# Weight-preparation turns over four PSUM banks, with the bias sums rearranged across engines

A Trainium2 kernel in raw Bass, reviewed for correctness before it was run.

## The reference

~~~python
import numpy as np
import jax
import jax.numpy as jnp
def _softmax(x, axis=-1):
    return jax.nn.softmax(x, axis=axis)
def _gelu(x):
    return jax.nn.gelu(x, approximate=True)
def _silu(x):
    return jax.nn.silu(x)
def _sigmoid(x):
    return jax.nn.sigmoid(x)
def _layernorm(x, axis=-1, eps=1e-05):
    m = jnp.mean(x, axis=axis, keepdims=True)
    v = jnp.var(x, axis=axis, keepdims=True)
    return (x - m) / jnp.sqrt(v + eps)
def _scatter_add(tgt, idx, src, axis=0):
    return tgt.at[idx].add(src)
def _segment_sum(src, seg, n):
    return jax.ops.segment_sum(src, seg, n)
kernel_name = 'mk_sandwich_d1_jaxref_r2_a587f1'
def setup_inputs(seed: int=0):
    np.random.seed(seed)
    _w = jnp.asarray
    def _L0_attn_setup():
        import jax, jax.numpy as jnp
        import numpy as np
        D_MODEL = 512
        STATE_DIM = 512
        LN_EPS = 1e-05
        def _layernorm(x, w, b):
            mu = jnp.mean(x, axis=-1, keepdims=True)
            var = jnp.mean(jnp.square(x - mu), axis=-1, keepdims=True)
            return (x - mu) * jax.lax.rsqrt(var + LN_EPS) * w + b
        def _diag_scan(alpha, u):
            def combine(e1, e2):
                a1, b1 = e1
                a2, b2 = e2
                return (a2 * a1, a2 * b1 + b2)
            _, h = jax.lax.associative_scan(combine, (alpha, u), axis=1)
            return h
        key = jax.random.key(seed)
        ks = jax.random.split(key, 8)
        x = jax.random.normal(ks[0], (4, 2048, D_MODEL), dtype=jnp.float32)
        W_alpha_w = jax.random.normal(ks[1], (STATE_DIM, D_MODEL), dtype=jnp.float32) * 0.01
        W_alpha_b = jnp.full((STATE_DIM,), 2.0, dtype=jnp.float32)
        W_B_w = jax.random.normal(ks[2], (STATE_DIM, D_MODEL), dtype=jnp.float32) * 0.02
        W_B_b = jnp.zeros((STATE_DIM,), dtype=jnp.float32)
        W_C_w = jax.random.normal(ks[3], (D_MODEL, STATE_DIM), dtype=jnp.float32) * 0.02
        W_C_b = jnp.zeros((D_MODEL,), dtype=jnp.float32)
        D_param = jax.random.normal(ks[4], (D_MODEL,), dtype=jnp.float32) * 0.01
        ln_w = jnp.ones((D_MODEL,), dtype=jnp.float32)
        ln_b = jnp.zeros((D_MODEL,), dtype=jnp.float32)
        return {'x': x, 'W_alpha_w': W_alpha_w, 'W_alpha_b': W_alpha_b, 'W_B_w': W_B_w, 'W_B_b': W_B_b, 'W_C_w': W_C_w, 'W_C_b': W_C_b, 'D_param': D_param, 'ln_w': ln_w, 'ln_b': ln_b}
    _L0_attn_in = _L0_attn_setup()
    def _L0_ffn_setup():
        import jax, jax.numpy as jnp
        import numpy as np
        IN_FEATURES = 512
        ACT_BITS = 4
        def _hadamard(size: int) -> np.ndarray:
            h = np.array([[1.0]], dtype=np.float64)
            while h.shape[0] < size:
                h = np.block([[h, h], [h, -h]])
            return (h / np.sqrt(size)).astype(np.float32)
        def _quantize_activations(x, bits=ACT_BITS):
            pos = 2 ** (bits - 1) - 1
            neg = 2 ** (bits - 1)
            scale = jnp.clip(jnp.max(jnp.abs(jax.lax.stop_gradient(x)), axis=-1, keepdims=True), 1e-05) / pos
            q = jnp.clip(jnp.round(x / scale), -neg, pos) * scale
            return x + jax.lax.stop_gradient(q - x)
        def _ternary_quantize_ste(w):
            scale = jnp.clip(jnp.mean(jnp.abs(jax.lax.stop_gradient(w)), axis=1, keepdims=True), 1e-05)
            n = w / scale
            tern = jnp.where(n > 0.5, 1.0, jnp.where(n < -0.5, -1.0, 0.0))
            q = tern * scale
            return w + jax.lax.stop_gradient(q - w)
        key = jax.random.key(seed)
        k1, k2 = jax.random.split(key)
        x = jax.random.normal(k1, (8, 4096, IN_FEATURES), dtype=jnp.float32)
        bound = 1.0 / np.sqrt(IN_FEATURES)
        weight = jax.random.uniform(k2, (512, IN_FEATURES), dtype=jnp.float32, minval=-bound, maxval=bound)
        return {'x': x, 'weight': weight}
    _L0_ffn_in = _L0_ffn_setup()
    _d = {'L0_attn_x': _L0_attn_in['x'], 'L0_attn_W_alpha_w': _L0_attn_in['W_alpha_w'], 'L0_attn_W_alpha_b': _L0_attn_in['W_alpha_b'], 'L0_attn_W_B_w': _L0_attn_in['W_B_w'], 'L0_attn_W_B_b': _L0_attn_in['W_B_b'], 'L0_attn_W_C_w': _L0_attn_in['W_C_w'], 'L0_attn_W_C_b': _L0_attn_in['W_C_b'], 'L0_attn_D_param': _L0_attn_in['D_param'], 'L0_attn_ln_w': _L0_attn_in['ln_w'], 'L0_attn_ln_b': _L0_attn_in['ln_b'], 'L0_ffn_weight': _L0_ffn_in['weight']}
    _x0 = _d['L0_attn_x']
    _d['L0_attn_x'] = jax.random.normal(jax.random.fold_in(jax.random.key(seed), 1), (2, 8192, 512), dtype=_x0.dtype)
    del _x0
    return _d
def reference(L0_attn_x, L0_attn_W_alpha_w, L0_attn_W_alpha_b, L0_attn_W_B_w, L0_attn_W_B_b, L0_attn_W_C_w, L0_attn_W_C_b, L0_attn_D_param, L0_attn_ln_w, L0_attn_ln_b, L0_ffn_weight):
    def _L0_attn_ref(x, W_alpha_w, W_alpha_b, W_B_w, W_B_b, W_C_w, W_C_b, D_param, ln_w, ln_b):
        import jax, jax.numpy as jnp
        import numpy as np
        D_MODEL = 512
        STATE_DIM = 512
        LN_EPS = 1e-05
        def _layernorm(x, w, b):
            mu = jnp.mean(x, axis=-1, keepdims=True)
            var = jnp.mean(jnp.square(x - mu), axis=-1, keepdims=True)
            return (x - mu) * jax.lax.rsqrt(var + LN_EPS) * w + b
        def _diag_scan(alpha, u):
            def combine(e1, e2):
                a1, b1 = e1
                a2, b2 = e2
                return (a2 * a1, a2 * b1 + b2)
            _, h = jax.lax.associative_scan(combine, (alpha, u), axis=1)
            return h
        residual = x
        xn = _layernorm(x, ln_w, ln_b)
        alpha = jax.nn.sigmoid(jnp.einsum('btd,nd->btn', xn, W_alpha_w) + W_alpha_b)
        u = jnp.einsum('btd,nd->btn', xn, W_B_w) + W_B_b
        h_all = _diag_scan(alpha, u)
        y = jnp.einsum('btn,dn->btd', h_all, W_C_w) + W_C_b + D_param * residual
        return y
    def _L0_ffn_ref(x, weight):
        import jax, jax.numpy as jnp
        import numpy as np
        IN_FEATURES = 512
        ACT_BITS = 4
        def _hadamard(size: int) -> np.ndarray:
            h = np.array([[1.0]], dtype=np.float64)
            while h.shape[0] < size:
                h = np.block([[h, h], [h, -h]])
            return (h / np.sqrt(size)).astype(np.float32)
        def _quantize_activations(x, bits=ACT_BITS):
            pos = 2 ** (bits - 1) - 1
            neg = 2 ** (bits - 1)
            scale = jnp.clip(jnp.max(jnp.abs(jax.lax.stop_gradient(x)), axis=-1, keepdims=True), 1e-05) / pos
            q = jnp.clip(jnp.round(x / scale), -neg, pos) * scale
            return x + jax.lax.stop_gradient(q - x)
        def _ternary_quantize_ste(w):
            scale = jnp.clip(jnp.mean(jnp.abs(jax.lax.stop_gradient(w)), axis=1, keepdims=True), 1e-05)
            n = w / scale
            tern = jnp.where(n > 0.5, 1.0, jnp.where(n < -0.5, -1.0, 0.0))
            q = tern * scale
            return w + jax.lax.stop_gradient(q - w)
        H = jnp.asarray(_hadamard(IN_FEATURES))
        xh = x @ H
        xq = _quantize_activations(xh)
        wq = _ternary_quantize_ste(weight)
        return jnp.einsum('bsi,oi->bso', xq, wq)
    x = L0_attn_x
    x = x + _layernorm(_L0_attn_ref(_layernorm(x, axis=-1), L0_attn_W_alpha_w, L0_attn_W_alpha_b, L0_attn_W_B_w, L0_attn_W_B_b, L0_attn_W_C_w, L0_attn_W_C_b, L0_attn_D_param, L0_attn_ln_w, L0_attn_ln_b), axis=-1)
    x = x + _layernorm(_L0_ffn_ref(_layernorm(x, axis=-1), L0_ffn_weight), axis=-1)
    return x
_drawn_inputs = setup_inputs
def setup_inputs(seed=0):
    import zlib
    import numpy as np
    out = dict(_drawn_inputs(seed))
    spreads = {'L0_attn_W_alpha_b': (2.0, 0.2),
     'L0_attn_W_B_b': (0.0, 0.1),
     'L0_attn_W_C_b': (0.0, 0.1),
     'L0_attn_ln_w': (1.0, 0.2),
     'L0_attn_ln_b': (0.0, 0.1)}
    factors = {}
    for name, (base, spread) in spreads.items():
        noise = np.random.default_rng([zlib.crc32(name.encode()), seed]).standard_normal(out[name].shape)
        drawn = base * np.exp(spread * noise) if base else spread * noise
        out[name] = jnp.asarray(drawn.astype(out[name].dtype))
    for name, factor in factors.items():
        out[name] = (out[name] * factor).astype(out[name].dtype)
    return out
~~~

## The kernel before

This version passed the check below.

Parts that the change does not touch are left out, as marked.

~~~python
from contextlib import ExitStack
import numpy as np
import concourse.bass as bass
from concourse import mybir
ALU = mybir.AluOpType
ACT = mybir.ActivationFunctionType
F32 = mybir.dt.float32
F16 = mybir.dt.float16
AX_X = mybir.AxisListType.X
RMAX = bass.bass_isa.ReduceOp.max
P = 128
EPS = 1e-5
ROUND = 1.5 * 2.0 ** 23
TINY = 1e-30
W_TOP = 2.0 ** 14
N_SCALE = 2.0 ** 11
Z_SCALE = 2.0 ** 10
H_TOP = 2.0 ** 15
LAG_N = 1
LAG_T1 = 2
LAG_D = 4
LAG_AU = 5
LAG_SPLIT = 6
LAG_Y = 9
LAG_Z = 10
LAG_Q = 11
LAG_F = 12
ROUND_BEATS = 16
def gated_scan_ternary_block(nc, x, Wa, ba, WB, bB, WC, bC, D, lw, lb, FW, ident, signs, out):
    B, T, DM = x.shape
    C = DM // P
    G = 4
    TILES = B * T // P
    GT = G * P
    assert B == 2 and C == 4 and DM == 512 and T % (2 * GT) == 0 and C == G
    assert TILES % ROUND_BEATS == 0
    SQ = float(np.sqrt(DM))
    HAD = float(np.float32(1.0 / np.sqrt(DM)))
    XS, DXS, OS, SS = ROUND_BEATS, 8, 4, 16
    with ExitStack() as ctx:
        def sb(name, shape, dt=F32):
            return ctx.enter_context(nc.sbuf_tensor(name, shape, dt))
        def bank(name):
            return ctx.enter_context(nc.psum_tensor(name, [P, DM], F32))
        def sem(name):
            return ctx.enter_context(nc.semaphore(name))
        WaT = sb("WaT", [P, 2, C, DM], F16)
        WBT = sb("WBT", [P, 2, C, DM], F16)
        WCT = sb("WCT", [P, 2, C, DM], F16)
# ... lines 50 to 98 left out
        qi = sb("qi", [P, SS, 1])
        Wa_raw, WB_raw = hf[:, 0, :, :], hf[:, 1, :, :]
        Wa_l, WB_l = xt[:, XS - 2 * C:XS - C, :], xt[:, XS - C:XS, :]
        WC_raw = sb("WC_raw", [P, C, DM])
        FW_raw = sb("FW_raw", [P, C, DM])
        WC_s = WB_l
        lwb = ob[:, 0, :]
        lbb = ob[:, 1, :]
        junk = ob[:, 3, :]
        cols = sb("cols", [P, 24, C])
        (ba_c, bB_c, baw, bBw, bap, bBp, rmA, rmB, wiA, wiB, saA, saB, ssq, nrm, ab, sig, isig,
         su, bu, asum, sc, hp, hn, swc) = [cols[:, n, :] for n in range(24)]
        one = sb("one", [P, 8])
        top, gtop, ginv, Gp = [one[:, n:n + 1] for n in range(4)]
        TA, TB, AL, UU, YY, XH, FF, TS = [bank(n) for n in ("TA", "TB", "AL", "UU", "YY", "XH", "FF", "TS")]
        turns = (TS, FF)
        TQ = TS[:, 0:DM // 2].bitcast(F16)
        x_loaded = [sem(f"x_loaded{n}") for n in range(XS)]
        stored = [sem(f"stored{n}") for n in range(OS)]
        wa_loaded = [sem(f"wa_loaded{j}") for j in range(C)]
        wb_loaded = [sem(f"wb_loaded{j}") for j in range(C)]
        (lw_loaded, ident_loaded, row_loaded, d_loaded, wc_loaded, fw_loaded, memset_done,
         prep_v, wl_done, w_scaled, w_turned, w_hi, w_lo, wlb_done, sums_done, norms_done, top_done, wc_hi,
         bnx_done, aggx_done, tx_done, powx_done, nbx_done, r1_done, er_done, gr_done, n1_done,
         T1_done, hi1_done, lo1_done, AL_done, U_done, sig_done, uev_done, scan_done,
# ... lines 124 to 127 left out
         nbf_done, fin_done, final_done) = [sem(n) for n in (
            "lw_loaded", "ident_loaded", "row_loaded", "d_loaded", "wc_loaded", "fw_loaded", "memset_done",
            "prep_v", "wl_done", "w_scaled", "w_turned", "w_hi", "w_lo", "wlb_done", "sums_done", "norms_done", "top_done", "wc_hi",
            "bnx_done", "aggx_done", "tx_done", "powx_done", "nbx_done", "r1_done", "er_done", "gr_done", "n1_done",
            "T1_done", "hi1_done", "lo1_done", "AL_done", "U_done", "sig_done", "uev_done", "scan_done",
# ... lines 133 to 136 left out
            "nbf_done", "fin_done", "final_done")]
        def wait(eng, s, count):
            if not isinstance(count, int) or count > 0:
                eng.wait_ge(s, count)
        def live(k0, tile):
            return not isinstance(k0, int) or 0 <= k0 + tile < TILES
        def steps_at(steps, k0, s):
            if isinstance(k0, int) and k0 == 0 and s in steps:
                for part in steps[s]:
                    part()
        def beats(eng, beat, last=LAG_F + 1):
            for s in range(ROUND_BEATS):
                beat(0, s)
            with eng.Fori(ROUND_BEATS, TILES - ROUND_BEATS + 1, ROUND_BEATS) as k0:
                for s in range(ROUND_BEATS):
                    beat(k0, s)
            for s in range(last):
                beat(TILES, s)
        def rows(k0, n):
            half = n // (2 * G)
            return (n // G) % 2, k0 * (P // 2) + half * GT + (n % G) * P
        block = ctx.enter_context(nc.Block())
        SUMS_A, SQUARES, SUMS_B, MAGNITUDES = C, 2 * C, 3 * C, 4 * C
        ready = {}
        @block.vector
        def _(dve):
            count = [0]
            def step(ins):
                count[0] += 1
                ins.then_inc(prep_v, 1)
                dve.wait_ge(prep_v, count[0])
            def top_of_rows(first, W_l, rm, blocks):
                for j in blocks:
                    dve.wait_ge(wl_done, first + j + 1)
                    step(nc.vector.tensor_reduce(rm[:, j:j + 1], W_l[:, j, :], AX_X, ALU.max,
                                                 apply_absolute_value=True))
            def row_scales(rm, wi, sa, name):
                step(nc.vector.tensor_scalar(rm, rm, TINY, None, ALU.max))
                step(nc.vector.reciprocal(wi, rm))
                step(nc.vector.tensor_scalar(wi, wi, W_TOP, None, ALU.mult))
                ready[name] = count[0]
                step(nc.vector.tensor_scalar(sa, rm, 1.0 / W_TOP, 1.0 / N_SCALE, ALU.mult, ALU.mult))
            def whole_bias(sums, badd, b_in, b_out, name):
                dve.wait_ge(row_loaded, 3 * 16)
                dve.wait_ge(sums_done, sums)
                step(nc.vector.tensor_tensor(b_out, badd, b_in, ALU.add))
                ready[name] = count[0]
            def low_parts(first, WT):
                for j in range(C):
                    dve.wait_ge(w_hi, first + j + 1)
                    nc.vector.tensor_tensor(WT[:, 1, :, j * P:(j + 1) * P],
                                            turns[j % 2][:, :].rearrange("p (c n) -> p c n", c=C),
                                            WT[:, 0, :, j * P:(j + 1) * P], ALU.subtract).then_inc(w_lo, 1)
            def state_scales():
                step(nc.vector.tensor_scalar(ab, bBp, -1.0, None, ALU.mult))
                step(nc.vector.tensor_tensor(ab, ab, bBp, ALU.max))
                dve.wait_ge(norms_done, 1)
                step(nc.vector.tensor_tensor(nrm, nrm, rmB, ALU.mult))
                step(nc.vector.scalar_tensor_tensor(out=sig, in0=nrm, scalar=SQ * 1.001, in1=ab,
                                                    op0=ALU.mult, op1=ALU.add))
                step(nc.vector.tensor_scalar(sig, sig, T / H_TOP, TINY, ALU.mult, ALU.max))
                ready["sig"] = count[0]
                step(nc.vector.reciprocal(isig, sig))
                step(nc.vector.tensor_tensor(su, saB, isig, ALU.mult))
                step(nc.vector.tensor_tensor(bu, bBp, isig, ALU.mult))
                ready["su"] = count[0]
            def wc_scale():
                dve.wait_ge(w_hi, 3 * C)
                step(nc.vector.tensor_reduce(top, WC_s.rearrange("p c d -> p (c d)"), AX_X, ALU.max,
                                             apply_absolute_value=True))
                ready["top"] = count[0]
                dve.wait_ge(top_done, 1)
                step(nc.vector.tensor_scalar(gtop, gtop, TINY, None, ALU.max))
                step(nc.vector.reciprocal(ginv, gtop))
                step(nc.vector.tensor_scalar(ginv, ginv, W_TOP, None, ALU.mult))
                step(nc.vector.tensor_scalar(Gp, gtop, 1.0 / W_TOP, None, ALU.mult))
                ready["ginv"] = count[0]
            def wc_low():
                dve.wait_ge(wc_hi, 1)
                step(nc.vector.scalar_tensor_tensor(out=WCT[:, 1, :, :].rearrange("p c d -> p (c d)"),
                                                    in0=WC_s.rearrange("p c d -> p (c d)"), scalar=ginv,
                                                    in1=WCT[:, 0, :, :].rearrange("p c d -> p (c d)"),
                                                    op0=ALU.mult, op1=ALU.subtract))
                ready["WC"] = count[0]
            def tern_scales():
                dve.wait_ge(sums_done, MAGNITUDES)
                step(nc.vector.tensor_scalar(sc, asum, 1.0 / DM, 1e-5, ALU.mult, ALU.max))
                step(nc.vector.tensor_scalar(hp, sc, 0.5, None, ALU.mult))
                step(nc.vector.tensor_scalar(hn, sc, -0.5, None, ALU.mult))
                step(nc.vector.tensor_scalar(swc, sc, HAD / Z_SCALE, None, ALU.mult))
            def tern(j):
                step(nc.vector.tensor_scalar(junk, FW_raw[:, j, :], hn[:, j:j + 1], None, ALU.is_lt))
                step(nc.vector.scalar_tensor_tensor(out=FW_raw[:, j, :], in0=FW_raw[:, j, :], scalar=hp[:, j:j + 1],
                                                    in1=junk, op0=ALU.is_gt, op1=ALU.subtract))
                ready["tern", j] = count[0]
            def diagonal():
                for j in range(C):
                    step(nc.vector.tensor_scalar(swbc[:, j * P:(j + 1) * P], I128[:, :], swc[:, j:j + 1],
                                                 None, ALU.mult))
                ready["diag"] = count[0]
            front = {2: [lambda: top_of_rows(0, Wa_l, rmA, range(C)), lambda: row_scales(rmA, wiA, saA, "A")],
                     3: [lambda: top_of_rows(C, WB_l, rmB, range(2))],
                     4: [lambda: top_of_rows(C, WB_l, rmB, range(2, C)), lambda: row_scales(rmB, wiB, saB, "B")],
                     6: [lambda: whole_bias(SUMS_B, bBw, bB_c, bBp, "bB"), state_scales]}
            during = {3: [lambda: low_parts(0, WaT)],
                      5: [lambda: low_parts(C, WBT), lambda: whole_bias(SUMS_A, baw, ba_c, bap, "ba")],
                      7: [wc_scale], 8: [wc_low],
                      9: [tern_scales, lambda: tern(0)],
                      10: [lambda: tern(1), lambda: tern(2)],
                      11: [lambda: tern(3), diagonal]}
            def low_of_rows(k0, t):
                if live(k0, t):
                    par, i = (t // G) % 2, t % G
                    wait(dve, hi1_done, k0 + t + 1)
                    nc.vector.scalar_tensor_tensor(
# ... lines 252 to 254 left out
            def beat(k0, s):
                y, z, p, f, a = s - LAG_Y, s - LAG_Z, s - LAG_Q, s - LAG_F, s - LAG_SPLIT
                m, d = s - LAG_N, s - LAG_D
                filling = isinstance(k0, int) and k0 == 0 and s < LAG_AU
                sx, sm, sy, sz, sp_, sf = s % SS, m % SS, y % SS, z % SS, p % SS, f % SS
                sfy = s % SS
                steps_at(front, k0, s)
                if live(k0, a):
                    par, j = (a // G) % 2, a % G
# ... lines 264 to 267 left out
                    start = hf[:, par, j, GT - 1:GT]
                    if isinstance(k0, int) and k0 + a < 2 * G:
                        start = 0.0
                    else:
                        wait(dve, scan_done, k0 + a - 2 * G + 1)
                    nc.vector.tensor_tensor_scan(hf[:, par, j, :], al[:, a % 2, :], UU[:, :], start,
                                                 ALU.mult, ALU.add).then_inc(scan_done, 1)
                if live(k0, z):
                    wait(dve, powz_done, k0 + z + 1)
# ... lines 277 to 298 left out
                if live(k0, m):
# ... lines 300 to 302 left out
                    nc.vector.tensor_scalar(ve_x[:, sm, 1:2], mv_x[:, sm, 1:2], EPS, None,
                                            ALU.add).then_inc(tx_done, 1)
                steps_at(during, k0, s)
                if live(k0, f):
# ... lines 307 to 310 left out
                if live(k0, y):
# ... lines 312 to 315 left out
                    nc.vector.scalar_tensor_tensor(out=yb[:, y % 2, :], in0=YY[:, :], scalar=gr[:, sy, :],
                                                   in1=dx[:, y % DXS, :], op0=ALU.mult,
                                                   op1=ALU.add).then_inc(yev_done, 1)
                if live(k0, f):
                    nc.vector.bn_aggr(mv_f[:, sf, :], st_f[:, sf, :]).then_inc(aggf_done, 1)
# ... lines 321 to 323 left out
                if live(k0, f):
                    wait(dve, aggf_done, k0 + f + 1)
                    nc.vector.tensor_scalar(ve_fy[:, sfy, 0:1], mv_f[:, sf, 1:2], EPS, None, ALU.add).then_inc(tf_done, 1)
                if live(k0, m):
                    wait(dve, powx_done, k0 + m + 1)
# ... lines 329 to 342 left out
                if live(k0, y):
                    wait(dve, aggy_done, k0 + y + 1)
                    nc.vector.tensor_tensor(ve_fy[:, sfy, 1:2], mv_y[:, sy, 1:2], er[:, sy, :],
                                            ALU.add).then_inc(ty_done, 1)
                if filling:
                    low_of_rows(k0, s - LAG_T1)
                if live(k0, d):
# ... lines 350 to 353 left out
                    nc.vector.scalar_tensor_tensor(out=dx[:, d % DXS, :], in0=bCb[:, :], scalar=r1[:, d % SS, :],
                                                   in1=dx[:, d % DXS, :], op0=ALU.mult,
                                                   op1=ALU.add).then_inc(db_done, 1)
                if live(k0, f):
                    wait(dve, powfy_done, k0 + y + 1)
# ... lines 359 to 364 left out
                if live(k0, z):
                    wait(dve, hi2_done, k0 + z + 1)
                    nc.vector.scalar_tensor_tensor(out=zT[:, z % 2, 1, :], in0=TB[:, :], scalar=Z_SCALE,
                                                   in1=zT[:, z % 2, 0, :], op0=ALU.mult,
                                                   op1=ALU.subtract).then_inc(lo2_done, 1)
                if live(k0, y):
                    wait(dve, powfy_done, k0 + y + 1)
                    nc.vector.scalar_tensor_tensor(out=xt[:, y % XS, :], in0=yb[:, y % 2, :], scalar=rs_fy[:, sfy, 1:2],
                                                   in1=xt[:, y % XS, :], op0=ALU.mult,
                                                   op1=ALU.add).then_inc(x1_done, 1)
                    wait(dve, x1_done, k0 + y + 1)
                    nc.vector.bn_stats(st_z[:, sy, :], xt[:, y % XS, :]).then_inc(bnz_done, 1)
# ... lines 377 to 385 left out
                if live(k0, y):
                    wait(dve, aggz_done, k0 + y + 1)
                    nc.vector.tensor_scalar(ve_z[:, sy, :], mv_z[:, sy, 1:2], EPS, None, ALU.add).then_inc(tz_done, 1)
            beats(dve, beat)
        @block.tensor
        def _(pe):
            def turn(n):
                j = n % C
                if n < 2 * C:
                    pe.wait_ge(w_scaled, n + 1)
                elif n < 3 * C:
                    pe.wait_ge(wc_loaded, 2 * 16)
                else:
                    pe.wait_ge(prep_v, ready["tern", j])
                if n >= 2:
                    pe.wait_ge(w_lo if n - 2 < 2 * C else w_hi, n - 1)
                for c in range(C):
                    if n < 2 * C:
                        src = (Wa_l, WB_l)[n // C][:, j, c * P:(c + 1) * P]
                    elif n < 3 * C:
                        src = WC_raw[:, c, j * P:(j + 1) * P]
                    else:
                        src = FW_raw[:, j, c * P:(c + 1) * P]
                    last = nc.tensor.transpose(turns[n % 2][:, c * P:(c + 1) * P], src, I128[:, :])
                last.then_inc(w_turned, 1)
            def row_turn():
                pe.wait_ge(prep_v, ready["diag"])
                pe.wait_ge(w_hi, 4 * C - 1)
                for j in range(C):
                    last = nc.tensor.matmul(TS[:, j * P:(j + 1) * P], ones[:, :], swbc[:, j * P:(j + 1) * P],
                                            start=True, stop=True)
                last.then_inc(w_turned, 1)
            def turns_of(a, b):
                for n in range(a, b):
                    turn(n)
            def last_turns():
                turns_of(3 * C + 1, 4 * C)
                row_turn()
            pe.wait_ge(ident_loaded, 16)
            pe.wait_ge(memset_done, 4)
            after_T1 = {3: [lambda: turns_of(0, C)], 4: [lambda: turns_of(C, C + 2)], 5: [lambda: turns_of(C + 2, 2 * C)],
                        6: [lambda: turns_of(2 * C, 2 * C + 2)], 7: [lambda: turns_of(2 * C + 2, 3 * C)],
                        9: [lambda: pe.wait_ge(prep_v, ready["WC"])],
                        10: [lambda: turn(3 * C)]}
            after_Y = {11: [last_turns]}
            def project(bk, WT, a, i_par, done):
                for p, (wh, nh) in enumerate(((0, 0), (1, 0), (0, 1))):
                    for c in range(C):
                        last = nc.tensor.matmul(bk[:, :], WT[:, wh, c, (a % G) * P:(a % G + 1) * P],
                                                nT[:, i_par, nh, c, :], start=p == 0 and c == 0,
                                                stop=p == 2 and c == C - 1)
                last.then_inc(done, 1)
            def project_states(k0, n):
                if live(k0, n):
                    par, i = (n // G) % 2, n % G
                    wait(pe, yev_done, k0 + n)
                    for c in range(C):
                        if i == 0:
                            wait(pe, hlo_done, k0 + n + c + 1)
                        for hh, wh in ((0, 0), (0, 1), (1, 0)):
                            last = nc.tensor.matmul(YY[:, :], hT[:, par, hh, c, i * P:(i + 1) * P], WCT[:, wh, c, :],
                                                    start=c == 0 and hh == wh == 0, stop=c == C - 1 and hh == 1)
                    last.then_inc(Y_done, 1)
            def beat(k0, s):
                n = s - LAG_T1
                if live(k0, n):
                    wait(pe, n1_done, k0 + n + 1)
                    wait(pe, lo1_done, k0 + n)
                    for c in range(C):
                        last = nc.tensor.transpose(TA[:, c * P:(c + 1) * P], n1[:, n % 2, c * P:(c + 1) * P], I128[:, :])
                    last.then_inc(T1_done, 1)
                steps_at(after_T1, k0, s)
                n = s - LAG_F
                if live(k0, n):
                    wait(pe, qT_done, k0 + n + 1)
                    wait(pe, fev_done, k0 + n)
                    for c in range(C):
                        last = nc.tensor.matmul(FF[:, :], qT[:, n % 2, c * P:(c + 1) * P], ternT[:, c, :],
                                                start=c == 0, stop=c == C - 1)
                    last.then_inc(F_done, 1)
                draining = isinstance(k0, int) and k0 == TILES and s >= LAG_AU
                if not draining or s == LAG_AU:
                    project_states(k0, s - LAG_Y)
                steps_at(after_Y, k0, s)
                a = s - LAG_AU
                if live(k0, a):
                    if a % G == 0:
                        wait(pe, lo1_done, k0 + a + G)
                    wait(pe, sig_done, k0 + a)
                    project(AL, WaT, a, (a // G) % 2, AL_done)
                n = s - LAG_Q
                if live(k0, n):
                    if isinstance(k0, int) and k0 + n == 0:
                        pe.wait_ge(w_hi, 4 * C + 2)
                    wait(pe, q16_done, k0 + n + 1)
                    wait(pe, qT_done, k0 + n)
                    for c in range(C):
                        last = nc.tensor.transpose(TQ[:, c * P:(c + 1) * P], q16[:, n % 2, c * P:(c + 1) * P], I16[:, :])
                    last.then_inc(T3_done, 1)
                n = s - LAG_Z
                if live(k0, n):
                    wait(pe, bf2_done, k0 + n + 1)
                    wait(pe, lo2_done, k0 + n)
                    for c in range(C):
                        last = nc.tensor.transpose(TB[:, c * P:(c + 1) * P], w2[:, n % 2, c * P:(c + 1) * P], I128[:, :])
                    last.then_inc(T2_done, 1)
                if live(k0, a):
                    wait(pe, scan_done, k0 + a)
                    project(UU, WBT, a, (a // G) % 2, U_done)
                if draining:
                    project_states(k0, s + 1 - LAG_Y)
                if live(k0, n):
                    wait(pe, lo2_done, k0 + n + 1)
                    wait(pe, q_done, k0 + n)
                    for c in range(C):
                        for hl in range(2):
                            last = nc.tensor.matmul(XH[:, c * P:(c + 1) * P], zT[:, n % 2, hl, c * P:(c + 1) * P],
                                                    S128[:, :], start=hl == 0, stop=hl == 1)
                    last.then_inc(XH_done, 1)
            beats(pe, beat)
        @block.scalar
        def _(act):
            def scale_rows(name, W_l, wi):
                act.wait_ge(prep_v, ready[name])
                for j in range(C):
                    nc.scalar.activation(W_l[:, j, :], W_l[:, j, :], ACT.Copy,
                                         scale=wi[:, j:j + 1]).then_inc(w_scaled, 1)
            summed = [0]
            def row_sums(func, W_b, sums, blocks, scale=1.0):
                for j in blocks:
                    if summed[0]:
                        act.wait_ge(sums_done, summed[0])
                    nc.scalar.activation(YY[:, :], W_b[:, j, :], func, scale=scale,
                                         accum_out=sums[:, j:j + 1]).then_inc(sums_done, 1)
                    summed[0] += 1
            def bias_sums_A(*blocks):
                act.wait_ge(wlb_done, blocks[-1] + 1)
                row_sums(ACT.Copy, Wa_raw, baw, blocks)
            def bias_sums_B():
                act.wait_ge(wlb_done, 2 * C)
                row_sums(ACT.Copy, WB_raw, bBw, range(C))
            def squares():
                act.wait_ge(w_scaled, 2 * C)
                row_sums(ACT.Square, WB_l, ssq, range(C), 1.0 / W_TOP)
            def magnitudes(*blocks):
                act.wait_ge(fw_loaded, 2 * 16)
                row_sums(ACT.Abs, FW_raw, asum, blocks)
            def high_parts(first, WT):
                for j in range(C):
                    act.wait_ge(w_turned, first + j + 1)
                    nc.scalar.activation(WT[:, 0, :, j * P:(j + 1) * P],
                                         turns[j % 2][:, :].rearrange("p (c n) -> p c n", c=C),
                                         ACT.Copy).then_inc(w_hi, 1)
            def state_scaled(a, b):
                act.wait_ge(prep_v, ready["sig"])
                for j in range(a, b):
                    act.wait_ge(w_turned, 2 * C + j + 1)
                    nc.scalar.activation(WC_s[:, j, :], turns[j % 2][:, :], ACT.Copy,
                                         scale=sig[:, j:j + 1]).then_inc(w_hi, 1)
            def wc_high():
                act.wait_ge(prep_v, ready["ginv"])
                nc.scalar.activation(WCT[:, 0, :, :].rearrange("p c d -> p (c d)"),
                                     WC_s.rearrange("p c d -> p (c d)"), ACT.Copy, scale=ginv).then_inc(wc_hi, 1)
            def tern_out(a, b):
                for j in range(a, b):
                    act.wait_ge(w_turned, 3 * C + j + 1)
                    nc.scalar.activation(ternT[:, :, j * P:(j + 1) * P],
                                         turns[j % 2][:, :].rearrange("p (c n) -> p c n", c=C),
                                         ACT.Copy).then_inc(w_hi, 1)
            def last_out():
                tern_out(1, C)
                act.wait_ge(w_turned, 4 * C + 1)
                nc.scalar.activation(swbc[:, :], TS[:, :], ACT.Copy).then_inc(w_hi, 1)
                nc.scalar.activation(I16[:, :], I128[:, :], ACT.Copy).then_inc(w_hi, 1)
            act.preload_act_table(ACT.Sigmoid)
            front = {4: [lambda: bias_sums_A(0, 1)], 5: [lambda: bias_sums_A(2, 3)],
                     6: [lambda: act.wait_ge(prep_v, ready["su"])]}
            after_hi1 = {2: [lambda: scale_rows("A", Wa_l, wiA)], 3: [lambda: high_parts(0, WaT)],
                         4: [lambda: scale_rows("B", WB_l, wiB)],
                         5: [lambda: high_parts(C, WBT), squares, bias_sums_B, lambda: act.wait_ge(prep_v, ready["ba"])],
                         6: [lambda: state_scaled(0, 2)], 7: [lambda: state_scaled(2, C)],
                         8: [wc_high], 10: [lambda: tern_out(0, 1)]}
            after_z = {11: [last_out]}
            before_n1 = {6: [lambda: magnitudes(0, 1)], 7: [lambda: magnitudes(2, 3)]}
            def beat(k0, s):
                steps_at(front, k0, s)
                a = s - LAG_SPLIT
                if live(k0, a):
                    j = a % G
                    wait(act, U_done, k0 + a + 1)
                    nc.scalar.activation(UU[:, :], UU[:, :], ACT.Identity, bias=bu[:, j:j + 1],
                                         scale=su[:, j:j + 1]).then_inc(uev_done, 1)
                n = s - LAG_T1
                if live(k0, n):
# ... lines 580 to 583 left out
                    nc.scalar.activation(nT[:, par, 0, :, i * P:(i + 1) * P], TA[:, :].rearrange("p (c t) -> p c t", c=C),
                                         ACT.Copy, scale=N_SCALE).then_inc(hi1_done, 1)
                steps_at(after_hi1, k0, s)
                if live(k0, a):
                    par, j = (a // G) % 2, a % G
                    wait(act, scan_done, k0 + a + 1)
                    if j == 0:
                        wait(act, Y_done, k0 + a - G)
                    nc.scalar.activation(hT[:, par, 0, j, :], hf[:, par, j, :], ACT.Copy).then_inc(hhi_done, 1)
                n = s - LAG_Z
                if live(k0, n):
# ... lines 595 to 619 left out
                if live(k0, n):
                    wait(act, T3_done, k0 + n + 1)
                    wait(act, F_done, k0 + n - 1)
                    nc.scalar.activation(qT[:, n % 2, :], TQ[:, :], ACT.Copy).then_inc(qT_done, 1)
                n = s - LAG_Z
                if live(k0, n):
                    wait(act, T2_done, k0 + n + 1)
                    wait(act, XH_done, k0 + n - 1)
                    nc.scalar.activation(zT[:, n % 2, 0, :], TB[:, :], ACT.Copy, scale=Z_SCALE).then_inc(hi2_done, 1)
                n = s - LAG_F
                if live(k0, n):
# ... lines 631 to 649 left out
        def _(pool):
# ... lines 651 to 655 left out
            def products(loaded, W_raw, W_l):
                pool.wait_ge(lw_loaded, 16)
                for j in range(C):
                    pool.wait_ge(loaded[j], 16)
                    nc.gpsimd.tensor_tensor(W_l[:, j, :], W_raw[:, j, :], lwb, ALU.mult).then_inc(wl_done, 1)
            def bias_products(W_raw):
                pool.wait_ge(row_loaded, 3 * 16)
                for j in range(C):
                    nc.gpsimd.tensor_tensor(W_raw[:, j, :], W_raw[:, j, :], lbb, ALU.mult).then_inc(wlb_done, 1)
            def norms():
                pool.wait_ge(sums_done, SQUARES)
                nc.gpsimd.tensor_tensor(nrm, ssq, pw[:, 1:2].broadcast_to([P, C]), ALU.pow).then_inc(norms_done, 1)
            def common_top():
                pool.wait_ge(prep_v, ready["top"])
                pool.partition_all_reduce(gtop, top, P, RMAX).then_inc(top_done, 1)
            front = {2: [lambda: products(wa_loaded, Wa_raw, Wa_l), lambda: pool.wait_ge(d_loaded, 16)],
                     3: [lambda: products(wb_loaded, WB_raw, WB_l)],
                     4: [lambda: bias_products(Wa_raw)], 5: [lambda: bias_products(WB_raw)],
                     6: [norms], 12: [lambda: pool.wait_ge(w_hi, 4 * C + 2)]}
            after_powx = {7: [common_top]}
            def halves(ap, stage):
                if stage == 1:
                    return ap[:, 0:DM // 2], ap[:, DM // 2:DM]
                v = ap.rearrange("p (g h b) -> p g h b", g=2, h=2)
                return v[:, :, 0, :], v[:, :, 1, :]
            def beat(k0, s):
                y, z, f, a = s - LAG_Y, s - LAG_Z, s - LAG_F, s - LAG_SPLIT
                steps_at(front, k0, s)
                if live(k0, a):
                    par, j = (a // G) % 2, a % G
# ... lines 686 to 688 left out
                if live(k0, z):
                    wait(pool, z_done, k0 + z + 1)
                    wait(pool, bf2_done, k0 + z)
                    (a0, a1), (o0, o1) = halves(zb[:, z % 2, :], 1), halves(w1[:, :], 1)
                    nc.gpsimd.tensor_tensor(o0, a0, a1, ALU.add)
                    nc.gpsimd.tensor_tensor(o1, a0, a1, ALU.subtract).then_inc(bf1_done, 1)
                n = s - LAG_N
                if live(k0, n):
                    q = n % SS
                    wait(pool, tx_done, k0 + n + 1)
                    nc.gpsimd.tensor_tensor(rs_x[:, q, :], ve_x[:, q, :], pw[:, 0:2], ALU.pow).then_inc(powx_done, 1)
                steps_at(after_powx, k0, s)
                if live(k0, z):
                    wait(pool, bf1_done, k0 + z + 1)
                    wait(pool, T2_done, k0 + z - 1)
                    (a0, a1), (o0, o1) = halves(w1[:, :], 2), halves(w2[:, z % 2, :], 2)
                    nc.gpsimd.tensor_tensor(o0, a0, a1, ALU.add)
                    nc.gpsimd.tensor_tensor(o1, a0, a1, ALU.subtract).then_inc(bf2_done, 1)
                if live(k0, y) or live(k0, f):
# ... lines 708 to 718 left out
                if live(k0, f):
                    wait(pool, fin_done, k0 + f + 1)
                    nc.gpsimd.tensor_tensor(ob[:, f % OS, :], ob[:, f % OS, :], xt[:, f % XS, :],
                                            ALU.add).then_inc(final_done, 1)
                if live(k0, y):
                    q = y % SS
# ... lines 725 to 728 left out
        def _(sp):
# ... lines 730 to 737 left out
            for j in range(2):
                sp.dma_start(Wa_raw[:, j, :], Wa[j * P:(j + 1) * P, :]).then_inc(wa_loaded[j], 16)
            sp.dma_start(I128[:, :], ident[:, :]).then_inc(ident_loaded, 16)
            load(0, 1)
            for j in range(2, C):
                sp.dma_start(Wa_raw[:, j, :], Wa[j * P:(j + 1) * P, :]).then_inc(wa_loaded[j], 16)
            sp.dma_start(Dbc[:, :], row(D)).then_inc(d_loaded, 16)
            sp.dma_start(lbb, row(lb)).then_inc(row_loaded, 16)
            sp.dma_start(ba_c, ba.rearrange("(j p) -> p j", p=P), allow_slow_non_contiguous=True).then_inc(row_loaded, 16)
            sp.dma_start(bB_c, bB.rearrange("(j p) -> p j", p=P), allow_slow_non_contiguous=True).then_inc(row_loaded, 16)
            load(0, 2)
            for j in range(C):
                sp.dma_start(WB_raw[:, j, :], WB[j * P:(j + 1) * P, :]).then_inc(wb_loaded[j], 16)
            for n in range(3, C + 2):
                load(0, n)
# ... lines 753 to 758 left out
            def beat(k0, s):
# ... lines 760 to 764 left out
                if live(k0, s) and not (isinstance(k0, int) and k0 + s < 2 * C):
                    if isinstance(k0, int) and k0 + s == XS - 2 * C:
                        sp.wait_ge(w_turned, C)
                    if isinstance(k0, int) and k0 + s == XS - C:
                        sp.wait_ge(prep_v, ready["WC"])
                    load(k0, s)
            beats(sp, beat, XS)
            for n in range(OS):
                sp.wait_ge(stored[n], 16 * TILES // OS)
_INS = ["L0_attn_x", "L0_attn_W_alpha_w", "L0_attn_W_alpha_b", "L0_attn_W_B_w", "L0_attn_W_B_b", "L0_attn_W_C_w",
        "L0_attn_W_C_b", "L0_attn_D_param", "L0_attn_ln_w", "L0_attn_ln_b", "L0_ffn_weight"]
def kernel(**inputs):
# ... lines 777 to 785 left out
    for name, a in given:
        arrays[f"in_{name}_dram"] = a
        args.append(nc.dram_tensor(f"in_{name}_dram", a.shape, mybir.dt.from_np(a.dtype), kind="ExternalInput").ap())
    x = given[0][1]
    args.append(nc.dram_tensor("out_0_dram", x.shape, mybir.dt.float32, kind="ExternalOutput").ap())
# ... lines 791 to 794 left out
~~~

## The change

The start-up work that scales, transposes and splits the weights is meant to stall the pipeline less. Transposed weight blocks now rotate through four PSUM banks (TS, FF, XH, TB) while the last two are still idle, so the four blocks of Wa, of WB and of WC are each turned in one go, a beat earlier for the first matrix. The bias sum for B moves from ScalarE to VectorE. The remaining ScalarE bias sums are gathered in beat 5, and GpSimd's bias products move behind its power step. Explicit `w_lo` waits before the first two projections replace ordering that used to come from the turn waits.

~~~diff
--- before.py
+++ after.py
@@ -110,9 +110,10 @@
          su, bu, asum, sc, hp, hn, swc) = [cols[:, n, :] for n in range(24)]
         one = sb("one", [P, 8])
         top, gtop, ginv, Gp = [one[:, n:n + 1] for n in range(4)]
         TA, TB, AL, UU, YY, XH, FF, TS = [bank(n) for n in ("TA", "TB", "AL", "UU", "YY", "XH", "FF", "TS")]
-        turns = (TS, FF)
+        def turned(n):
+            return (TS, FF, XH, TB)[n % 4] if n < 3 * C else (TS, FF)[n % 2]
         TQ = TS[:, 0:DM // 2].bitcast(F16)
         x_loaded = [sem(f"x_loaded{n}") for n in range(XS)]
         stored = [sem(f"stored{n}") for n in range(OS)]
         wa_loaded = [sem(f"wa_loaded{j}") for j in range(C)]
@@ -155,9 +156,9 @@
         def rows(k0, n):
             half = n // (2 * G)
             return (n // G) % 2, k0 * (P // 2) + half * GT + (n % G) * P
         block = ctx.enter_context(nc.Block())
-        SUMS_A, SQUARES, SUMS_B, MAGNITUDES = C, 2 * C, 3 * C, 4 * C
+        SQUARES, BIAS_SUMS, MAGNITUDES = C, 2 * C, 3 * C
         ready = {}
         @block.vector
         def _(dve):
             count = [0]
@@ -175,18 +176,23 @@
                 step(nc.vector.reciprocal(wi, rm))
                 step(nc.vector.tensor_scalar(wi, wi, W_TOP, None, ALU.mult))
                 ready[name] = count[0]
                 step(nc.vector.tensor_scalar(sa, rm, 1.0 / W_TOP, 1.0 / N_SCALE, ALU.mult, ALU.mult))
-            def whole_bias(sums, badd, b_in, b_out, name):
+            def whole_bias_A():
                 dve.wait_ge(row_loaded, 3 * 16)
-                dve.wait_ge(sums_done, sums)
-                step(nc.vector.tensor_tensor(b_out, badd, b_in, ALU.add))
-                ready[name] = count[0]
+                dve.wait_ge(sums_done, BIAS_SUMS)
+                step(nc.vector.tensor_tensor(bap, baw, ba_c, ALU.add))
+                ready["ba"] = count[0]
+            def whole_bias_B():
+                for j in range(C):
+                    dve.wait_ge(wlb_done, C + j + 1)
+                    step(nc.vector.tensor_reduce(bBw[:, j:j + 1], WB_raw[:, j, :], AX_X, ALU.add))
+                step(nc.vector.tensor_tensor(bBp, bBw, bB_c, ALU.add))
             def low_parts(first, WT):
                 for j in range(C):
                     dve.wait_ge(w_hi, first + j + 1)
                     nc.vector.tensor_tensor(WT[:, 1, :, j * P:(j + 1) * P],
-                                            turns[j % 2][:, :].rearrange("p (c n) -> p c n", c=C),
+                                            turned(first + j)[:, :].rearrange("p (c n) -> p c n", c=C),
                                             WT[:, 0, :, j * P:(j + 1) * P], ALU.subtract).then_inc(w_lo, 1)
             def state_scales():
                 step(nc.vector.tensor_scalar(ab, bBp, -1.0, None, ALU.mult))
                 step(nc.vector.tensor_tensor(ab, ab, bBp, ALU.max))
@@ -236,11 +242,11 @@
                 ready["diag"] = count[0]
             front = {2: [lambda: top_of_rows(0, Wa_l, rmA, range(C)), lambda: row_scales(rmA, wiA, saA, "A")],
                      3: [lambda: top_of_rows(C, WB_l, rmB, range(2))],
                      4: [lambda: top_of_rows(C, WB_l, rmB, range(2, C)), lambda: row_scales(rmB, wiB, saB, "B")],
-                     6: [lambda: whole_bias(SUMS_B, bBw, bB_c, bBp, "bB"), state_scales]}
+                     6: [whole_bias_A, whole_bias_B, state_scales]}
             during = {3: [lambda: low_parts(0, WaT)],
-                      5: [lambda: low_parts(C, WBT), lambda: whole_bias(SUMS_A, baw, ba_c, bap, "ba")],
+                      5: [lambda: low_parts(C, WBT)],
                       7: [wc_scale], 8: [wc_low],
                       9: [tern_scales, lambda: tern(0)],
                       10: [lambda: tern(1), lambda: tern(2)],
                       11: [lambda: tern(3), diagonal]}
@@ -396,18 +402,19 @@
                 elif n < 3 * C:
                     pe.wait_ge(wc_loaded, 2 * 16)
                 else:
                     pe.wait_ge(prep_v, ready["tern", j])
-                if n >= 2:
-                    pe.wait_ge(w_lo if n - 2 < 2 * C else w_hi, n - 1)
+                back = 4 if n < 3 * C else 2
+                if n >= back:
+                    pe.wait_ge(w_lo if n - back < 2 * C else w_hi, n - back + 1)
                 for c in range(C):
                     if n < 2 * C:
                         src = (Wa_l, WB_l)[n // C][:, j, c * P:(c + 1) * P]
                     elif n < 3 * C:
                         src = WC_raw[:, c, j * P:(j + 1) * P]
                     else:
                         src = FW_raw[:, j, c * P:(c + 1) * P]
-                    last = nc.tensor.transpose(turns[n % 2][:, c * P:(c + 1) * P], src, I128[:, :])
+                    last = nc.tensor.transpose(turned(n)[:, c * P:(c + 1) * P], src, I128[:, :])
                 last.then_inc(w_turned, 1)
             def row_turn():
                 pe.wait_ge(prep_v, ready["diag"])
                 pe.wait_ge(w_hi, 4 * C - 1)
@@ -422,10 +429,10 @@
                 turns_of(3 * C + 1, 4 * C)
                 row_turn()
             pe.wait_ge(ident_loaded, 16)
             pe.wait_ge(memset_done, 4)
-            after_T1 = {3: [lambda: turns_of(0, C)], 4: [lambda: turns_of(C, C + 2)], 5: [lambda: turns_of(C + 2, 2 * C)],
-                        6: [lambda: turns_of(2 * C, 2 * C + 2)], 7: [lambda: turns_of(2 * C + 2, 3 * C)],
+            after_T1 = {2: [lambda: turns_of(0, C)], 4: [lambda: turns_of(C, 2 * C)],
+                        6: [lambda: turns_of(2 * C, 3 * C)],
                         9: [lambda: pe.wait_ge(prep_v, ready["WC"])],
                         10: [lambda: turn(3 * C)]}
             after_Y = {11: [last_turns]}
             def project(bk, WT, a, i_par, done):
@@ -471,8 +478,10 @@
                 if live(k0, a):
                     if a % G == 0:
                         wait(pe, lo1_done, k0 + a + G)
                     wait(pe, sig_done, k0 + a)
+                    if isinstance(k0, int) and k0 + a == 0:
+                        pe.wait_ge(w_lo, C)
                     project(AL, WaT, a, (a // G) % 2, AL_done)
                 n = s - LAG_Q
                 if live(k0, n):
                     if isinstance(k0, int) and k0 + n == 0:
@@ -490,8 +499,10 @@
                         last = nc.tensor.transpose(TB[:, c * P:(c + 1) * P], w2[:, n % 2, c * P:(c + 1) * P], I128[:, :])
                     last.then_inc(T2_done, 1)
                 if live(k0, a):
                     wait(pe, scan_done, k0 + a)
+                    if isinstance(k0, int) and k0 + a == 0:
+                        pe.wait_ge(w_lo, 2 * C)
                     project(UU, WBT, a, (a // G) % 2, U_done)
                 if draining:
                     project_states(k0, s + 1 - LAG_Y)
                 if live(k0, n):
@@ -517,14 +528,11 @@
                         act.wait_ge(sums_done, summed[0])
                     nc.scalar.activation(YY[:, :], W_b[:, j, :], func, scale=scale,
                                          accum_out=sums[:, j:j + 1]).then_inc(sums_done, 1)
                     summed[0] += 1
-            def bias_sums_A(*blocks):
-                act.wait_ge(wlb_done, blocks[-1] + 1)
-                row_sums(ACT.Copy, Wa_raw, baw, blocks)
-            def bias_sums_B():
-                act.wait_ge(wlb_done, 2 * C)
-                row_sums(ACT.Copy, WB_raw, bBw, range(C))
+            def bias_sums():
+                act.wait_ge(wlb_done, C)
+                row_sums(ACT.Copy, Wa_raw, baw, range(C))
             def squares():
                 act.wait_ge(w_scaled, 2 * C)
                 row_sums(ACT.Square, WB_l, ssq, range(C), 1.0 / W_TOP)
             def magnitudes(*blocks):
@@ -533,15 +541,15 @@
             def high_parts(first, WT):
                 for j in range(C):
                     act.wait_ge(w_turned, first + j + 1)
                     nc.scalar.activation(WT[:, 0, :, j * P:(j + 1) * P],
-                                         turns[j % 2][:, :].rearrange("p (c n) -> p c n", c=C),
+                                         turned(first + j)[:, :].rearrange("p (c n) -> p c n", c=C),
                                          ACT.Copy).then_inc(w_hi, 1)
             def state_scaled(a, b):
                 act.wait_ge(prep_v, ready["sig"])
                 for j in range(a, b):
                     act.wait_ge(w_turned, 2 * C + j + 1)
-                    nc.scalar.activation(WC_s[:, j, :], turns[j % 2][:, :], ACT.Copy,
+                    nc.scalar.activation(WC_s[:, j, :], turned(2 * C + j)[:, :], ACT.Copy,
                                          scale=sig[:, j:j + 1]).then_inc(w_hi, 1)
             def wc_high():
                 act.wait_ge(prep_v, ready["ginv"])
                 nc.scalar.activation(WCT[:, 0, :, :].rearrange("p c d -> p (c d)"),
@@ -549,21 +557,20 @@
             def tern_out(a, b):
                 for j in range(a, b):
                     act.wait_ge(w_turned, 3 * C + j + 1)
                     nc.scalar.activation(ternT[:, :, j * P:(j + 1) * P],
-                                         turns[j % 2][:, :].rearrange("p (c n) -> p c n", c=C),
+                                         turned(3 * C + j)[:, :].rearrange("p (c n) -> p c n", c=C),
                                          ACT.Copy).then_inc(w_hi, 1)
             def last_out():
                 tern_out(1, C)
                 act.wait_ge(w_turned, 4 * C + 1)
                 nc.scalar.activation(swbc[:, :], TS[:, :], ACT.Copy).then_inc(w_hi, 1)
                 nc.scalar.activation(I16[:, :], I128[:, :], ACT.Copy).then_inc(w_hi, 1)
             act.preload_act_table(ACT.Sigmoid)
-            front = {4: [lambda: bias_sums_A(0, 1)], 5: [lambda: bias_sums_A(2, 3)],
-                     6: [lambda: act.wait_ge(prep_v, ready["su"])]}
+            front = {6: [lambda: act.wait_ge(prep_v, ready["su"])]}
             after_hi1 = {2: [lambda: scale_rows("A", Wa_l, wiA)], 3: [lambda: high_parts(0, WaT)],
                          4: [lambda: scale_rows("B", WB_l, wiB)],
-                         5: [lambda: high_parts(C, WBT), squares, bias_sums_B, lambda: act.wait_ge(prep_v, ready["ba"])],
+                         5: [lambda: high_parts(C, WBT), squares, bias_sums, lambda: act.wait_ge(prep_v, ready["ba"])],
                          6: [lambda: state_scaled(0, 2)], 7: [lambda: state_scaled(2, C)],
                          8: [wc_high], 10: [lambda: tern_out(0, 1)]}
             after_z = {11: [last_out]}
             before_n1 = {6: [lambda: magnitudes(0, 1)], 7: [lambda: magnitudes(2, 3)]}
@@ -669,11 +676,10 @@
                 pool.wait_ge(prep_v, ready["top"])
                 pool.partition_all_reduce(gtop, top, P, RMAX).then_inc(top_done, 1)
             front = {2: [lambda: products(wa_loaded, Wa_raw, Wa_l), lambda: pool.wait_ge(d_loaded, 16)],
                      3: [lambda: products(wb_loaded, WB_raw, WB_l)],
-                     4: [lambda: bias_products(Wa_raw)], 5: [lambda: bias_products(WB_raw)],
                      6: [norms], 12: [lambda: pool.wait_ge(w_hi, 4 * C + 2)]}
-            after_powx = {7: [common_top]}
+            after_powx = {4: [lambda: bias_products(Wa_raw)], 5: [lambda: bias_products(WB_raw)], 7: [common_top]}
             def halves(ap, stage):
                 if stage == 1:
                     return ap[:, 0:DM // 2], ap[:, DM // 2:DM]
                 v = ap.rearrange("p (g h b) -> p g h b", g=2, h=2)
~~~

## The check

The check is the build for the chip, then a run in the instruction-level simulator with its race detector on. The run must end, and the outputs must be finite and agree with the reference within bounds. The ways it can end:

A. it passes
B. a data race: two accesses to the same memory (SBUF, PSUM or DRAM) that nothing orders, a PSUM bank conflict among them
C. a semaphore race: a wait that different increments can meet, or an increment or clear that is not ordered with a wait and can change what the wait sees
D. deadlock or hang: instructions wait on each other for ever, whether the build finds the cycle, the simulator stops, or the run times out
E. NaN or inf turns up in an output or on the way
F. wrong values: finite, but they differ from the reference by more than the check allows
G. a read of memory that was never written or still holds another tile's data, or an access out of bounds
H. the build refuses the kernel: no space, an operand or instruction that the hardware rules do not allow, or a check of the builder such as low-precision accumulation
I. the chip stops the program with an error

## The review, before the run

**Bank reuse in the turns (highest risk).** `turned(n)` gives TS, FF, XH, TB for n = 0..11, then TS, FF.
- For n = 4..11, `back` is 4 and the wait is `w_lo >= n - 3`, that is 1..8. VectorE's low part of turn n-4 is done, and it had itself waited on `w_hi` for ScalarE's read of that bank.
- Turn 12 writes TS, last filled by turn 8. That needs `w_hi >= 9`, and the wait is 11.
- Turn 13 writes FF (turn 9): needs 10, waits 12.
- Turns 14 and 15 wait 13 and 14, exactly the reads of 12 and 13.
- `row_turn` waits 15, the read of turn 14.
- All readers index consistently: `turned(first + j)`, `turned(2 * C + j)`, `turned(3 * C + j)`.

**XH and TB handed to the main pipeline.** The first pipeline write to TB is the beat-10 transpose, whose own wait `lo2_done >= 0` is vacuous. The last preparation reads are turns 10 and 11 in `state_scaled(2, C)`, counts 11 and 12 of `w_hi`. PE's beat 9 does `pe.wait_ge(prep_v, ready["WC"])`. VectorE reaches that count only after `dve.wait_ge(w_hi, 3 * C)` in `wc_scale`. Both banks are free by then.

**Projections against weights.** AL for a = 0 now waits `w_lo >= 4` and U waits `w_lo >= 8`. Each low part followed its `w_hi`, so both halves of WaT and WBT are ordered. Later tiles inherit this. The guard `k0 + a == 0` cannot fire in the loop or the drain.

**Sum counts.** ScalarE's order is squares (1–4), bias sums A (5–8), magnitudes (9–12). The constants 4, 8, 12 match `norms`, `whole_bias_A` and `tern_scales`. The writes to YY stay chained by `sums_done`.

**Deadlock, beats 2–6.**
- Beat 2: PE finishes T1(0) before the turns. `w_scaled` needs ScalarE's hi1(0), VectorE's row maxima and GpSimd's products, and none of these needs a turn.
- Beat 4: turns 4–7 need `w_scaled` 5–8 (ScalarE beat 4) and `w_lo` 1–4 (VectorE beat 3, fed by the beat-2 turns).
- Beat 5: ScalarE now waits for `ready["ba"]`, which VectorE produces at the front of beat 6. VectorE must therefore finish beat 5 without ScalarE's later beat-5 work.
  - Its visible needs are `w_hi` 5–8, hi1(3) and `powx_done`, all issued before that wait or by GpSimd. The scan is not live at beat 5.
  - `whole_bias_A` needs sums 8, issued before the wait. It precedes `whole_bias_B`, which needs GpSimd's beat-5 products. `norms` needs only squares.
  - No cycle is visible.

**Aliased buffers.**
- Wa_raw is `hf[:, 0]`. The first scan writes it in beat 6 after the front's wait on sums 8, so ScalarE's reads are over.
- WB_raw is `hf[:, 1]`. VectorE reads it after `wlb_done` 5–8 and the scan first overwrites it at beat 10 on the same engine.
- Wa_l is reloaded only after `w_turned >= 4`.
- WB_l is rewritten as WC_s only after turns 4–7 (`w_turned >= 9`) and after squares on the same engine.
- `lbb` is last read by GpSimd in beat 5. VectorE has waited on that before it reaches `ready["su"]`, which ScalarE waits for before it writes `ob`.

**Implicit ordering removed.** GpSimd's wait on `row_loaded` now follows its power step, but `whole_bias_A` waits on that semaphore itself. The `d_loaded` wait stays in front of beat 2.

**Semaphores.** `w_hi`, `w_lo`, `w_turned`, `sums_done`, `wlb_done` and `prep_v` each have one incrementing engine.

**Operands and numerics.** The new `tensor_reduce` runs along the free axis in fp32, `[P, 512]` to `[P, 1]`. The PSUM page of the Trainium skill says an accumulation start clears a bank's bits, so earlier transposes in XH cannot leak: each column slice begins with `start=hl == 0`.

**Least trusted.** The ScalarE beat-5 wait on `ready["ba"]`. A hidden VectorE wait late in beat 5 on ScalarE's n1(4) or sig(0) would close a cycle. The tasks live there (among them statistics for tile 4, dx for tile 1, the low part of tile 3) give no reason for one.

A 90%, B 3%, C 1%, D 3%, E 0.5%, F 1%, G 0.5%, H 0.5%, I 0.5%.
Forecast: A.

## The result

The version passed the check.

## An earlier try

An earlier version of this change failed with a data race:

~~~text
RaceCondition: Single-core race (core 0)
READ(WBT) without proper synchronization with prior op WRITE(WBT) which is Activation instruction #21, but this READ is only synchronized with Activation instructions through #20.
Prior Instruction I-4914 : ACT Activation wait:S[w_turned]>=5 out=[dt.float16@WBT_set:[[4096, 128], [512, 4], [1, 128]]] in=[dt.float32@TS_set:[[512, 128], [1, 512]], 0, 1, 0] func=ActivationFunctionType.Copy  update:S[w_hi]++1
Current Instruction I-2425 :  PE Matmult out=[dt.float32@UU_set:[[512, 128], [1, 512]]] in=[dt.float16@nT_set:[[8192, 128], [1, 512]], dt.float16@WBT_set:[[4096, 128], [1, 128]]] start_tensor_calc=True stop_tensor_calc=False tile_size=(128, 128) tile_position=(0, 0) 
~~~

From that version to this one:

~~~diff
--- before.py
+++ after.py
@@ -473,18 +473,20 @@
                 draining = isinstance(k0, int) and k0 == TILES and s >= LAG_AU
                 if not draining or s == LAG_AU:
                     project_states(k0, s - LAG_Y)
                 steps_at(after_Y, k0, s)
                 a = s - LAG_AU
                 if live(k0, a):
                     if a % G == 0:
                         wait(pe, lo1_done, k0 + a + G)
                     wait(pe, sig_done, k0 + a)
+                    if isinstance(k0, int) and k0 + a == 0:
+                        pe.wait_ge(w_lo, C)
                     project(AL, WaT, a, (a // G) % 2, AL_done)
                 n = s - LAG_Q
                 if live(k0, n):
                     if isinstance(k0, int) and k0 + n == 0:
                         pe.wait_ge(w_hi, 4 * C + 2)
                     wait(pe, q16_done, k0 + n + 1)
                     wait(pe, qT_done, k0 + n)
                     for c in range(C):
                         last = nc.tensor.transpose(TQ[:, c * P:(c + 1) * P], q16[:, n % 2, c * P:(c + 1) * P], I16[:, :])
@@ -492,18 +494,20 @@
                 n = s - LAG_Z
                 if live(k0, n):
                     wait(pe, bf2_done, k0 + n + 1)
                     wait(pe, lo2_done, k0 + n)
                     for c in range(C):
                         last = nc.tensor.transpose(TB[:, c * P:(c + 1) * P], w2[:, n % 2, c * P:(c + 1) * P], I128[:, :])
                     last.then_inc(T2_done, 1)
                 if live(k0, a):
                     wait(pe, scan_done, k0 + a)
+                    if isinstance(k0, int) and k0 + a == 0:
+                        pe.wait_ge(w_lo, 2 * C)
                     project(UU, WBT, a, (a // G) % 2, U_done)
                 if draining:
                     project_states(k0, s + 1 - LAG_Y)
                 if live(k0, n):
                     wait(pe, lo2_done, k0 + n + 1)
                     wait(pe, q_done, k0 + n)
                     for c in range(C):
                         for hl in range(2):
                             last = nc.tensor.matmul(XH[:, c * P:(c + 1) * P], zT[:, n % 2, hl, c * P:(c + 1) * P],
~~~

## Why

The earlier try shows one place where the change can fail. It differed from this version only by lacking the two `w_lo` waits, and it failed with a READ of WBT by the matmul into UU against ScalarE's write of WBT. That ScalarE write waited on `S[w_turned]>=5`, so it is the high part of turn 4, block 0 of WBT.

The numbers explain the report.
- `project` for tile a reads only the columns `(a % G) * P:(a % G + 1) * P`, so U of tile 0 needs block 0 of WBT. Its low part is count 5 of `w_lo`.
- Before the change, turn 7 ran in beat 5 ahead of the projections and waited `n - 1`, which is `w_lo >= 6`. That wait was written for bank reuse and also covered block 0.
- After the change, `back` is 4, so turn 7 waits only `w_lo >= 4`. Turn 8, the first to wait for 5, comes in beat 6.
- PE also waits `lo1_done` for 4 in beat 5, which reaches ScalarE's hi1 of tile 3. In ScalarE's code the WBT high parts come just after that. This fits "only synchronized with Activation instructions through #20", though the number itself cannot be counted from the visible lines.

`pe.wait_ge(w_lo, 2 * C)` before U of tile 0 closes the gap. VectorE's `low_parts` waits on `w_hi` for each block, so the high parts are covered too. Tiles 1 to 3 come after turns 8 to 11, which wait for 5 to 8.

The other added wait, `pe.wait_ge(w_lo, C)` before AL, asks for what turn 7 has already waited for. By this count it is redundant, and `C + 1` would be enough for U of tile 0. Both waits were added together, so neither variant was run alone.

**Bank rotation.** Turns 4 to 11 each reuse the bank of four turns earlier, and `n - back + 1` is exactly the low-part count of that turn. Turns 12 to 15 return to two banks, and `w_hi` 11 to 14 covers the previous reads of TS and FF. Keeping `back` at 4 for turn 14 would ask only for `w_hi >= 11`, although the read of turn 12 is count 13; that is not run.

**XH and TB.** Their last preparation reads are turns 10 and 11, `w_hi` counts 11 and 12. Pipeline use starts at beat 10. PE's beat 9 waits `ready["WC"]`, which VectorE reaches only after `dve.wait_ge(w_hi, 3 * C)`.

**ScalarE in beat 5.** ScalarE runs hi1 of tile 3, the WBT high parts, the squares and the bias sums, and then waits for `ready["ba"]`. VectorE runs `low_parts(C, WBT)` in beat 5 and produces `ready["ba"]` at the front of beat 6, in `whole_bias_A`. What VectorE visibly needs from ScalarE before that, `w_hi` 5 to 8, the hi1 of tile 3 and `sums_done` 8, all stands before ScalarE's wait. `whole_bias_A` also precedes `whole_bias_B`. The pass shows that the omitted lines add no cycle.

**Sums.** ScalarE issues squares, bias sums A and magnitudes in that order, which matches 4, 8 and 12. With the old constants, `norms` would have waited for 8 and `whole_bias` for A for 4, which the squares alone would meet; that mix is not run.

The evidence does not settle whether the change saves time, since no timing is shown.

## On a chip

No run on a chip is shown. By the Trainium skill's PSUM page, two engines in one bank and quadrant at once raise an error and can return wrong data, so the rotation through TS, FF, XH and TB rests on the `w_turned`, `w_hi` and `w_lo` increments, which the code attaches to the last transpose of each turn and to the instructions that read the banks. Whether the earlier turns actually shorten the start-up on silicon rests on nothing shown.

## The review in hindsight

The forecast was right, and the step that decided it was the one under "Projections against weights": "AL for a = 0 now waits `w_lo >= 4` and U waits `w_lo >= 8`." By the counts above, the U wait is what removes the race of the earlier try; the two waits were not run apart.

The review did not say why that wait is necessary. Working out turn 7's count on both sides of the change, `w_lo >= 6` before and `w_lo >= 4` after, would have shown that the U wait carries the fix and that the AL wait repeats turn 7's.

The beat-5 wait on `ready["ba"]` was reasonably named as the least trusted place, because part of VectorE's beat is left out; the pass closes it. The bank, alias and sum counts hold up on recount.

## What to carry to other kernels

When a buffer rotation gets deeper, its reuse waits ask for older events. List every other reader that relied on the old, stronger wait: here a turn's wait for bank reuse was also what ordered a projection after the weight writes. For each such reader, count the strongest value its engine has waited for by then, compare it with the count of the producing write, and add an explicit wait where it falls short. The first use deserves the closest count, since later trips may be covered by later waits.
